# A change to a kernel

A Trainium2 kernel in raw Bass. Each change is traced through the code before it is run; then its result is given, and at the end why.

## The inputs

From the reference program:

~~~python
kernel_name = 'mk_dlrm_tower_d1_rec_r8_6ca9dd'
~~~

The reference program's inputs, by name, type and shape:

~~~text
r_dense_features: float32 [512, 128]
ids: int32 [512, 26]
tbl_0: float32 [1000, 128]
tbl_1: float32 [1250, 128]
tbl_2: float32 [125000, 128]
tbl_3: float32 [1000, 128]
tbl_4: float32 [1250, 128]
tbl_5: float32 [1250, 128]
tbl_6: float32 [1250, 128]
tbl_7: float32 [1250, 128]
tbl_8: float32 [1250, 128]
tbl_9: float32 [1250, 128]
tbl_10: float32 [1250, 128]
tbl_11: float32 [12500, 128]
tbl_12: float32 [1250, 128]
tbl_13: float32 [1250, 128]
tbl_14: float32 [1250, 128]
tbl_15: float32 [1000, 128]
tbl_16: float32 [1000, 128]
tbl_17: float32 [12500, 128]
tbl_18: float32 [12500, 128]
tbl_19: float32 [1000, 128]
tbl_20: float32 [1000, 128]
tbl_21: float32 [12500, 128]
tbl_22: float32 [12500, 128]
tbl_23: float32 [1250, 128]
tbl_24: float32 [12500, 128]
tbl_25: float32 [1000, 128]
W_top1: float32 [607, 512]
b_top1: float32 [512]
W_top2: float32 [512, 256]
b_top2: float32 [256]
W_top3: float32 [256, 1]
~~~

## The kernel

This version passes the check below.

~~~python
from contextlib import ExitStack
import concourse.bass as bass
from concourse import mybir
F32 = mybir.dt.float32
F32R = mybir.dt.float32r
F16 = mybir.dt.float16
I32 = mybir.dt.int32
ALU = mybir.AluOpType
ACT = mybir.ActivationFunctionType
P = 128
def dlrm_tower(nc, dense, ids, tables, W_top1, b_top1, W_top2, b_top2, W_top3, out):
    B, D = dense.shape
    T = len(tables)
    F = T + 1
    NT = B // P
    N1, N2 = W_top1.shape[1], W_top2.shape[1]
    C1, C2 = N1 // P, N2 // P
    M = F - 1
    PAIRS = F * (F - 1) // 2
    ZC = 3
    ZP = PAIRS // ZC
    GS = 16
    NG = P // GS
    TC = 8
    TV = 6
    small = [f for f in range(T) if tables[f].shape[0] <= TC * P and tables[f].shape[0] % TC == 0]
    TR = tables[small[0]].shape[0] // TC
    small = [f for f in small if tables[f].shape[0] == TR * TC][:6]
    K = len(small)
    small_slot = [T - 1 - f for f in small]
    turned = [r for r in range(1, F) if r not in small_slot] + [0]
    groups = [turned[n:n + 4] for n in range(0, len(turned), 4)]
    NX = len(groups)
    XD, XA = NX - NX // 2, NX // 2
    dense_group = next(g for g in range(NX) if F - 1 in groups[g])
    assert D == P and ZP * ZC == PAIRS and ZP <= P and GS * M <= 512 and N1 <= 512 and NT % 2 == 0
    assert K % 2 == 0 and K <= 6 and TR * TC <= 2048 and B <= 512 and 0 not in small_slot and dense_group % 2 == 0
    def runs(group):
        found = []
        for k, r in enumerate(group):
            if found and r == found[-1][0] + found[-1][2]:
                found[-1][2] += 1
            else:
                found.append([r, k, 1])
        return found
    def pair_start(f):
        return f * (F - 1) - f * (f - 1) // 2
    with ExitStack() as ctx:
        def sb(name, shape, dt=F32):
            return ctx.enter_context(nc.sbuf_tensor(name, shape, dt))
        def ps(name):
            return ctx.enter_context(nc.psum_tensor(name, [P, 512], F32))
        def sem(name):
            return ctx.enter_context(nc.semaphore(name))
        ident = sb("ident", [P, P])
        anti = sb("anti", [M, M])
        row_of = sb("row_of", [TR, TC])
        ids_sb = sb("ids_sb", [P, NT, T], I32)
        ids_f = sb("ids_f", [P, NT, K])
        ids_t = sb("ids_t", [K, B], F16)
        pick = sb("pick", [K, K, TR], F16)
        ids_wide = sb("ids_wide", [TR, K * B])
        table = sb("table", [TR, 2, TC * D])
        table_hi = sb("table_hi", [TR, 2, TC * D], F32R)
        table_lo = sb("table_lo", [TR, 2, TC * D], F32R)
        distance = sb("distance", [TR, 2, B])
        hot = sb("hot", [TR, 2, TC, B], F32R)
        small_rows = sb("small_rows", [D, K * B])
        rows = sb("rows", [P, 2, F, D])
        xt = sb("xt", [D, P, F])
        gram = sb("gram", [M, P, M])
        z = sb("z", [P, PAIRS])
        zt = sb("zt", [ZP, ZC, P])
        dense_t = sb("dense_t", [D, P])
        h1 = sb("h1", [P, C1, P])
        h2 = sb("h2", [P, C2, P])
        w1_first = sb("w1_first", [D, N1])
        w1_last = sb("w1_last", [D, N1])
        w1_dense = sb("w1_dense", [D, N1])
        w1_pairs = sb("w1_pairs", [ZP, ZC, N1])
        w2 = sb("w2", [P, C1, N2])
        w3 = sb("w3", [P, C2])
        b1 = sb("b1", [P, C1])
        b2 = sb("b2", [P, C2])
        y = sb("y", [1, B])
        x_bank = [ps("x_bank0"), ps("x_bank1")]
        g_bank = [ps("g_bank0"), ps("g_bank1")]
        z_bank = ps("z_bank")
        h_bank = [ps("h_bank0"), ps("h_bank1")]
        y_bank = ps("y_bank")
        spread_bank = [z_bank, y_bank, *h_bank, *x_bank]
        def h1_out(c):
            return h_bank[c % 2][:, c // 2 * P:c // 2 * P + P]
        h2_out = [h_bank[0][:, 3 * P:4 * P], z_bank[:, ZC * P:ZC * P + P]]
        assert C2 == 2 and C1 == 4 and ZC == 3
        ids_loaded = sem("ids_loaded")
        consts_cleared = sem("consts_cleared")
        consts_ready = sem("consts_ready")
        ids_float = sem("ids_float")
        ids_turned = sem("ids_turned")
        ids_t_ready = sem("ids_t_ready")
        ids_spread = sem("ids_spread")
        ids_wide_ready = sem("ids_wide_ready")
        table_loaded = [sem("table_loaded0"), sem("table_loaded1")]
        act_warm = sem("act_warm")
        hi_ready = sem("hi_ready")
        lo_ready = sem("lo_ready")
        distance_ready = sem("distance_ready")
        hot_ready_v = sem("hot_ready_v")
        hot_ready_s = sem("hot_ready_s")
        small_summed = sem("small_summed")
        small_copied = sem("small_copied")
        gathered = [[sem(f"gathered{p}_{g}") for g in range(NX)] for p in range(2)]
        dense_loaded = [sem("dense_loaded0"), sem("dense_loaded1")]
        w1_loaded = sem("w1_loaded")
        w1_dense_ready = sem("w1_dense_ready")
        weights_loaded = sem("weights_loaded")
        x_turned = sem("x_turned")
        x_ready = [sem("x_ready_v"), sem("x_ready_s")]
        small_placed = [sem("small_placed_v"), sem("small_placed_s")]
        dense_ready = sem("dense_ready")
        g_summed = sem("g_summed")
        g_copied = [sem("g_copied_v"), sem("g_copied_s")]
        z_turned = sem("z_turned")
        z_copied = sem("z_copied")
        zt_turned = sem("zt_turned")
        zt_copied = sem("zt_copied")
        h1_summed = [sem("h1_summed0"), sem("h1_summed1")]
        h1_ready = [sem("h1_ready_v"), sem("h1_ready_s")]
        h2_summed = [sem("h2_summed0"), sem("h2_summed1")]
        h2_ready = [sem("h2_ready_v"), sem("h2_ready_s")]
        y_summed = sem("y_summed")
        y_ready = sem("y_ready")
        y_stored = sem("y_stored")
        block = ctx.enter_context(nc.Block())
        @block.sync
        def _(sp):
            def load_table(i):
                sp.dma_start(table[:, i % 2, :], tables[small[i]].rearrange("(p c) d -> p (c d)", c=TC),
                             ).then_inc(table_loaded[i % 2], 16)
            def load_dense(t):
                sp.dma_start(rows[:, t % 2, F - 1, :], dense[t * P:t * P + P, :]).then_inc(dense_loaded[t % 2], 16)
            sp.dma_start(ids_sb[:], ids.rearrange("(t p) f -> p t f", p=P)).then_inc(ids_loaded, 16)
            load_table(0)
            load_table(1)
            load_dense(0)
            load_dense(1)
            sp.dma_start(w1_first[:], W_top1[0:D, :]).then_inc(w1_loaded, 16)
            sp.dma_start(w1_last[:], W_top1[D + PAIRS:D + PAIRS + D, :]).then_inc(w1_loaded, 16)
            for i in range(2, K):
                sp.wait_ge(hi_ready, i - 1)
                sp.wait_ge(lo_ready, i - 1)
                load_table(i)
                if i == 2:
                    sp.dma_start(w1_pairs[:], W_top1[D:D + PAIRS, :].rearrange("(c p) n -> p c n", c=ZC),
                                 ).then_inc(weights_loaded, 16)
                    sp.dma_start(w2[:], W_top2.rearrange("(c p) n -> p c n", c=C1)).then_inc(weights_loaded, 16)
                    with nc.allow_non_contiguous_dma(reason="columns of a few hundred words, once"):
                        sp.dma_start(b1[:], b_top1.rearrange("(c p) -> p c", c=C1)).then_inc(weights_loaded, 16)
                        sp.dma_start(b2[:], b_top2.rearrange("(c p) -> p c", c=C2)).then_inc(weights_loaded, 16)
                        sp.dma_start(w3[:], W_top3.rearrange("(c p) o -> p (c o)", c=C2),
                                     ).then_inc(weights_loaded, 16)
            for t in range(2, NT):
                sp.wait_ge(x_turned, NX * (t - 1))
                load_dense(t)
            sp.wait_ge(y_ready, 1)
            sp.dma_start(out.rearrange("n o -> o n"), y[:]).then_inc(y_stored, 16)
            sp.wait_ge(y_stored, 16)
        @block.gpsimd
        def _(pool):
            nc.gpsimd.memset(ident[:], 0.0).then_inc(consts_cleared, 1)
            nc.gpsimd.memset(anti[:], 0.0).then_inc(consts_cleared, 1)
            pool.wait_ge(consts_cleared, 2)
            nc.gpsimd.affine_select(out=ident[:], in_=ident[:], compare_op=ALU.not_equal, fill=1.0, base=0,
                                    pattern=[[-1, P]], channel_multiplier=1).then_inc(consts_ready, 1)
            nc.gpsimd.affine_select(out=anti[:], in_=anti[:], compare_op=ALU.not_equal, fill=1.0,
                                    base=-(M - 1), pattern=[[1, M]], channel_multiplier=1).then_inc(consts_ready, 1)
            nc.gpsimd.iota(row_of[:], pattern=[[1, TC]], base=0, channel_multiplier=TC,
                           allow_small_or_imprecise_dtypes=True).then_inc(consts_ready, 1)
            pool.wait_ge(ids_loaded, 16)
            for t in range(NT):
                if t >= 2:
                    pool.wait_ge(x_turned, NX * (t - 1))
                for g in range(NX):
                    for r in groups[g]:
                        if r < T:
                            pool.indirect_dma_start(
                                rows[:, t % 2, r, :], None, tables[T - 1 - r],
                                bass.IndirectOffsetOnAxis(ids_sb[:, t, T - 1 - r:T - r], 0),
                            ).then_inc(gathered[t % 2][g], 16)
        @block.tensor
        def _(pe):
            def spread_ids():
                pe.wait_ge(consts_ready, 3)
                pe.wait_ge(ids_float, 1)
                for t in range(NT):
                    mm = pe.transpose(x_bank[0][0:K, t * P:t * P + P], ids_f[:, t, :], ident[:])
                mm.then_inc(ids_turned, 1)
                pe.wait_ge(ids_t_ready, 1)
                for i in range(K):
                    pe.matmul(spread_bank[i][0:TR, 0:B], pick[:, i, :], ids_t[:], start=True,
                              stop=True).then_inc(ids_spread, 1)
            def look_up(i, q):
                pe.wait_ge(hi_ready, i + 1)
                if not isinstance(i, int) or i >= 2:
                    pe.wait_ge(small_copied, i - 1)
                for c in range(TC):
                    if c < TV:
                        pe.wait_ge(hot_ready_v, TV * i + c + 1)
                    else:
                        pe.wait_ge(hot_ready_s, (TC - TV) * i + c - TV + 1)
                    pe.matmul(g_bank[q][:, 0:B], table_hi[:, q, c * D:c * D + D], hot[:, q, c, :],
                              start=(c == 0), stop=False)
                pe.wait_ge(lo_ready, i + 1)
                for c in range(TC):
                    mm = pe.matmul(g_bank[q][:, 0:B], table_lo[:, q, c * D:c * D + D], hot[:, q, c, :],
                                   start=False, stop=(c == TC - 1))
                mm.then_inc(small_summed, 1)
            def turn_group(p, i, g):
                t = 2 * i + p
                n = sum(r < T for r in groups[g])
                pe.wait_ge(gathered[p][g], 16 * n * i + 16 * n)
                if g == dense_group:
                    pe.wait_ge(dense_loaded[p], 16 * i + 16)
                if g >= 2:
                    pe.wait_ge(x_ready[g % 2], (XD, XA)[g % 2] * t + g // 2)
                for k, r in enumerate(groups[g]):
                    mm = pe.transpose(x_bank[g % 2][:, k * P:k * P + P], rows[:, p, r, :], ident[:])
                mm.then_inc(x_turned, 1)
            def interact(p, i):
                t = 2 * i + p
                pe.wait_ge(small_placed[0], t + 1)
                pe.wait_ge(small_placed[1], t + 1)
                pe.wait_ge(x_ready[1], XA * t + XA)
                pe.wait_ge(x_ready[0], XD * t + XD)
                for g in range(NG):
                    if g >= 2:
                        pe.wait_ge(g_copied[g % 2], NG // 2 * t + g // 2)
                    for k in range(GS):
                        s = GS * g + k
                        mm = pe.matmul(g_bank[g % 2][0:M, k * M:k * M + M], xt[:, s, 0:M], xt[:, s, 1:F],
                                       start=True, stop=True)
                    mm.then_inc(g_summed, 1)
            def layer1_dense(p, i):
                t = 2 * i + p
                pe.wait_ge(dense_ready, t + 1)
                for c in range(C1):
                    if c == C1 - 1:
                        pe.wait_ge(g_copied[0], NG // 2 * t + NG // 2)
                        pe.wait_ge(g_copied[1], NG // 2 * t + NG // 2)
                    pe.matmul(h1_out(c), w1_dense[:, c * P:c * P + P], dense_t[:], start=(c < 2), stop=False,
                              skip_group_check=True)
            def pairs(p, i):
                for f in range(F - 1):
                    n = F - 1 - f
                    at = pair_start(f)
                    mm = pe.transpose(z_bank[:, at:at + n], gram[0:n, :, F - 2 - f], anti[0:n, M - n:M])
                mm.then_inc(z_turned, 1)
            def turn_pairs(p, i):
                t = 2 * i + p
                pe.wait_ge(z_copied, t + 1)
                for c in range(ZC):
                    mm = pe.transpose(z_bank[0:ZP, c * P:c * P + P], z[:, c * ZP:c * ZP + ZP], ident[:])
                mm.then_inc(zt_turned, 1)
            def layer1_pairs(p, i):
                t = 2 * i + p
                pe.wait_ge(zt_copied, t + 1)
                for bank in range(2):
                    for c in range(bank, C1, 2):
                        for k in range(ZC):
                            mm = pe.matmul(h1_out(c), w1_pairs[:, k, c * P:c * P + P], zt[:, k, :],
                                           start=False, stop=(k == ZC - 1), skip_group_check=True)
                    mm.then_inc(h1_summed[bank], 1)
            def layer2(p, i):
                t = 2 * i + p
                for half in range(2):
                    pe.wait_ge(h1_ready[half], t + 1)
                    for c in range(C2):
                        for k in range(half, C1, 2):
                            mm = pe.matmul(h2_out[c], w2[:, k, c * P:c * P + P], h1[:, k, :],
                                           start=(k == 0), stop=(k == C1 - 1))
                        if half == 1:
                            mm.then_inc(h2_summed[c], 1)
            def layer3(p, i):
                t = 2 * i + p
                pe.wait_ge(h2_ready[0], t + 1)
                pe.wait_ge(h2_ready[1], t + 1)
                for c in range(C2):
                    mm = pe.matmul(y_bank[0:1, bass.ts(t, P)], w3[:, c:c + 1], h2[:, c, :],
                                   start=(c == 0), stop=(c == C2 - 1))
                mm.then_inc(y_summed, 1)
            def finish_tile(p, i, between):
                layer1_dense(p, i)
                pairs(p, i)
                for step, gs in ((turn_pairs, (0,)), (layer1_pairs, (1,)), (layer2, (2,)), (layer3, (3,))):
                    if between:
                        for g in gs:
                            turn_group(1 - p, i, g)
                    step(p, i)
                if between:
                    for g in range(4, NX):
                        turn_group(1 - p, i, g)
            spread_ids()
            for i in range(2):
                look_up(i, i)
            with nc.tensor.Fori(1, K // 2) as u:
                for q in range(2):
                    look_up(2 * u + q, q)
            pe.wait_ge(ids_wide_ready, K)
            pe.wait_ge(small_copied, K)
            pe.wait_ge(w1_dense_ready, 1)
            pe.wait_ge(weights_loaded, 80)
            with nc.tensor.Fori(0, NT // 2) as i:
                for g in range(NX):
                    turn_group(0, i, g)
                interact(0, i)
                finish_tile(0, i, True)
                interact(1, i)
                finish_tile(1, i, False)
        def copy_group(eng_copy, g):
            for r, k, n in runs(groups[g]):
                op = eng_copy(
                    xt[:, :, r:r + n].rearrange("d s r -> d r s"),
                    x_bank[g % 2][:, k * P:(k + n) * P].rearrange("d (r s) -> d r s", r=n),
                )
            return op
        @block.vector
        def _(dve):
            dve.wait_ge(consts_ready, 3)
            for n in range(K):
                nc.vector.tensor_copy(pick[:, n, :], ident[0:K, n:n + 1].to_broadcast([K, TR]))
            dve.wait_ge(ids_loaded, 16)
            for f, n, m in runs(small):
                op = nc.vector.tensor_copy(ids_f[:, :, n:n + m], ids_sb[:, :, f:f + m])
            op.then_inc(ids_float, 1)
            dve.wait_ge(ids_turned, 1)
            nc.vector.tensor_copy(ids_t[:], x_bank[0][0:K, 0:B]).then_inc(ids_t_ready, 1)
            def split_and_mark(i, q):
                if not isinstance(i, int) or i >= 2:
                    dve.wait_ge(small_summed, i - 1)
                dve.wait_ge(ids_wide_ready, i + 1)
                for c in range(TV):
                    nc.vector.tensor_scalar(hot[:, q, c, :], ids_wide[:, bass.ts(i, B)], row_of[:, c:c + 1], None,
                                            ALU.is_equal).then_inc(hot_ready_v, 1)
                dve.wait_ge(hi_ready, i + 1)
                nc.vector.tensor_tensor(table_lo[:, q, :], table[:, q, :], table_hi[:, q, :].bitcast(F32),
                                        ALU.subtract).then_inc(lo_ready, 1)
            for i in range(2):
                split_and_mark(i, i)
            with nc.vector.Fori(1, K // 2) as u:
                for q in range(2):
                    split_and_mark(2 * u + q, q)
            dve.wait_ge(w1_loaded, 32)
            nc.vector.tensor_tensor(w1_dense[:], w1_first[:], w1_last[:], ALU.add).then_inc(w1_dense_ready, 1)
            dve.wait_ge(small_copied, K)
            dve.wait_ge(weights_loaded, 80)
            def place(t, g):
                dve.wait_ge(x_turned, NX * t + g + 1)
                copy_group(nc.vector.tensor_copy, g).then_inc(x_ready[0], 1)
                if g == 0:
                    for n in range(0, K, 2):
                        op = nc.vector.tensor_copy(xt[:, :, small_slot[n]], small_rows[:, bass.ds(n * B + P * t, P)])
                    op.then_inc(small_placed[0], 1)
            def keep_products(t):
                for g in range(0, NG, 2):
                    dve.wait_ge(g_summed, NG * t + g + 1)
                    nc.vector.tensor_copy(gram[:, GS * g:GS * g + GS, :],
                                          g_bank[0][0:M, 0:GS * M].rearrange("r (s f) -> r s f", f=M),
                                          ).then_inc(g_copied[0], 1)
            def finish_tile(t, between):
                dve.wait_ge(z_turned, t + 1)
                nc.vector.tensor_copy(z[:], z_bank[:, 0:PAIRS]).then_inc(z_copied, 1)
                if between:
                    place(t + 1, 0)
                dve.wait_ge(h1_summed[0], t + 1)
                for c in range(0, C1, 2):
                    op = nc.vector.tensor_scalar(h1[:, c, :], h1_out(c), b1[:, c:c + 1], 0.0, ALU.add, ALU.max)
                op.then_inc(h1_ready[0], 1)
                if between:
                    place(t + 1, 2)
                dve.wait_ge(h2_summed[0], t + 1)
                nc.vector.tensor_scalar(h2[:, 0, :], h2_out[0], b2[:, 0:1], 0.0, ALU.add,
                                        ALU.max).then_inc(h2_ready[0], 1)
                if between:
                    for g in range(4, NX, 2):
                        place(t + 1, g)
            with nc.vector.Fori(0, NT // 2) as i:
                for g in range(0, NX, 2):
                    place(2 * i, g)
                keep_products(2 * i)
                finish_tile(2 * i, True)
                keep_products(2 * i + 1)
                finish_tile(2 * i + 1, False)
            dve.wait_ge(y_summed, NT)
            nc.vector.tensor_copy(y[:], y_bank[0:1, 0:B]).then_inc(y_ready, 1)
        @block.scalar
        def _(act):
            def widen_and_split(i, q):
                act.wait_ge(table_loaded[q], 16 * (i // 2) + 16 if isinstance(i, int) else 8 * i - 8 * q + 16)
                if not isinstance(i, int) or i >= 2:
                    act.wait_ge(small_summed, i - 1)
                nc.scalar.copy(table_hi[:, q, :], table[:, q, :]).then_inc(hi_ready, 1)
                act.wait_ge(ids_wide_ready, i + 1)
                for c in range(TV, TC):
                    nc.scalar.activation(distance[:, c % 2, :], ids_wide[:, bass.ts(i, B)], ACT.Abs,
                                         bias=row_of[:, c:c + 1], scale=-1.0).then_inc(distance_ready, 1)
                    act.wait_ge(distance_ready, (TC - TV) * i + c - TV + 1)
                    nc.scalar.activation(hot[:, q, c, :], distance[:, c % 2, :], ACT.Relu, bias=1.0,
                                         scale=-1.0).then_inc(hot_ready_s, 1)
            def copy_small(i, q):
                act.wait_ge(small_summed, i + 1)
                nc.scalar.copy(small_rows[:, bass.ts(i, B)], g_bank[q][:, 0:B]).then_inc(small_copied, 1)
            def widen(i):
                act.wait_ge(ids_spread, i + 1)
                nc.scalar.copy(ids_wide[:, i * B:i * B + B], spread_bank[i][0:TR, 0:B]).then_inc(ids_wide_ready, 1)
            act.wait_ge(consts_ready, 3)
            nc.scalar.activation(distance[:, 0, 0:TC], row_of[:], ACT.Abs).then_inc(act_warm, 1)
            act.wait_ge(act_warm, 1)
            widen(0)
            widen_and_split(0, 0)
            widen(1)
            widen_and_split(1, 1)
            copy_small(0, 0)
            for i in range(2, K):
                widen(i)
            with nc.scalar.Fori(1, K // 2) as u:
                for q in range(2):
                    widen_and_split(2 * u + q, q)
                    copy_small(2 * u + q - 1, 1 - q)
            copy_small(K - 1, 1)
            act.wait_ge(weights_loaded, 80)
            def place(t, g):
                act.wait_ge(x_turned, NX * t + g + 1)
                copy_group(nc.scalar.copy, g).then_inc(x_ready[1], 1)
                if g == 1:
                    for n in range(1, K, 2):
                        op = nc.scalar.copy(xt[:, :, small_slot[n]], small_rows[:, bass.ds(n * B + P * t, P)])
                    op.then_inc(small_placed[1], 1)
            def keep_products(t):
                act.wait_ge(x_ready[0], XD * t + dense_group // 2 + 1)
                nc.scalar.copy(dense_t[:], xt[:, :, F - 1]).then_inc(dense_ready, 1)
                for g in range(1, NG, 2):
                    act.wait_ge(g_summed, NG * t + g + 1)
                    nc.scalar.copy(gram[:, GS * g:GS * g + GS, :],
                                   g_bank[1][0:M, 0:GS * M].rearrange("r (s f) -> r s f", f=M),
                                   ).then_inc(g_copied[1], 1)
            def finish_tile(t, between):
                act.wait_ge(zt_turned, t + 1)
                nc.scalar.copy(zt[:], z_bank[0:ZP, 0:ZC * P].rearrange("r (c s) -> r c s", c=ZC)).then_inc(zt_copied, 1)
                if between:
                    place(t + 1, 1)
                act.wait_ge(h1_summed[1], t + 1)
                for c in range(1, C1, 2):
                    op = nc.scalar.activation(h1[:, c, :], h1_out(c), ACT.Relu, bias=b1[:, c:c + 1])
                op.then_inc(h1_ready[1], 1)
                act.wait_ge(h2_summed[1], t + 1)
                nc.scalar.activation(h2[:, 1, :], h2_out[1], ACT.Relu, bias=b2[:, 1:2]).then_inc(h2_ready[1], 1)
                if between:
                    for g in range(3, NX, 2):
                        place(t + 1, g)
            with nc.scalar.Fori(0, NT // 2) as i:
                for g in range(1, NX, 2):
                    place(2 * i, g)
                keep_products(2 * i)
                finish_tile(2 * i, True)
                keep_products(2 * i + 1)
                finish_tile(2 * i + 1, False)
def kernel(**inputs):
    import numpy as np
    import concourse.bacc as bacc
    from concourse import mybir as _mybir
    from concourse.bass_utils import run_bass_kernel_spmd
    nc = bacc.Bacc("TRN2", target_bir_lowering=False, num_devices=1)
    arrays, args = {}, {}
    for name, value in inputs.items():
        a = np.ascontiguousarray(value)
        arrays[f"in_{name}"] = a
        args[name] = nc.dram_tensor(f"in_{name}", a.shape, _mybir.dt.from_np(a.dtype), kind="ExternalInput").ap()
    samples = inputs["r_dense_features"].shape[0]
    out = nc.dram_tensor("out_y", (samples, 1), _mybir.dt.float32, kind="ExternalOutput").ap()
    tables = [args[f"tbl_{f}"] for f in range(inputs["ids"].shape[1])]
    dlrm_tower(nc, args["r_dense_features"], args["ids"], tables, args["W_top1"], args["b_top1"],
               args["W_top2"], args["b_top2"], args["W_top3"], out)
    r = run_bass_kernel_spmd(nc, [arrays], core_ids=[0])
    return r.results[0]["out_y"]
~~~

## The check

Each version is built for the chip and then run in the instruction-level simulator with its race detector on. The run must end, and the outputs must be finite and agree with the reference within bounds. A version can fail by a data race, a semaphore race, a deadlock, NaN or inf, wrong values, a read of memory that it has not written, or a refusal by the build. The simulator fills memory that was never written with NaN and refuses most reads of bytes that still belong to an earlier tile. The race detector takes semaphore waits and drains, with what follows from them, as order. Queue order serves between TensorE's matmuls and transposes, except in the row-tile case below; on another engine it does not order a compute instruction's write after an earlier compute instruction's read, whatever the distance. It also counts as data races, when nothing orders them, two engines on one PSUM bank and 32-partition quadrant, reads included; two matmuls from different row tiles of one tiling mode into one bank and quadrant; and two Pool instructions in which different Q7 cores both read or both write the same 16 partitions, the cores being counted from each operand's start partition. A wait on an engine's compute instruction covers its earlier compute instructions. Most reads of SBUF or PSUM bytes last written under another tensor's name are refused, padding included.

## Change 1, to the kernel above

~~~diff
--- before.py
+++ after.py
@@ -35,6 +35,7 @@
     dense_group = next(g for g in range(NX) if F - 1 in groups[g])
     assert D == P and ZP * ZC == PAIRS and ZP <= P and GS * M <= 512 and N1 <= 512 and NT % 2 == 0
     assert K % 2 == 0 and K <= 6 and TR * TC <= 2048 and B <= 512 and 0 not in small_slot and dense_group % 2 == 0
+    first_groups = [[], [0], [1], [2], [3], [4, 5]]
     def runs(group):
         found = []
         for k, r in enumerate(group):
@@ -202,7 +203,7 @@
                               stop=True).then_inc(ids_spread, 1)
             def look_up(i, q):
                 pe.wait_ge(hi_ready, i + 1)
-                if not isinstance(i, int) or i >= 2:
+                if i >= 2:
                     pe.wait_ge(small_copied, i - 1)
                 for c in range(TC):
                     if c < TV:
@@ -295,28 +296,25 @@
                 for step, gs in ((turn_pairs, (0,)), (layer1_pairs, (1,)), (layer2, (2,)), (layer3, (3,))):
                     if between:
                         for g in gs:
-                            turn_group(1 - p, i, g)
+                            turn_group(1 - p, i + p, g)
                     step(p, i)
                 if between:
                     for g in range(4, NX):
-                        turn_group(1 - p, i, g)
+                        turn_group(1 - p, i + p, g)
             spread_ids()
-            for i in range(2):
-                look_up(i, i)
-            with nc.tensor.Fori(1, K // 2) as u:
-                for q in range(2):
-                    look_up(2 * u + q, q)
-            pe.wait_ge(ids_wide_ready, K)
+            for i in range(K):
+                look_up(i, i % 2)
+                if i == 1:
+                    pe.wait_ge(ids_wide_ready, K)
+                for g in first_groups[i]:
+                    turn_group(0, 0, g)
             pe.wait_ge(small_copied, K)
-            pe.wait_ge(w1_dense_ready, 1)
-            pe.wait_ge(weights_loaded, 80)
-            with nc.tensor.Fori(0, NT // 2) as i:
-                for g in range(NX):
-                    turn_group(0, i, g)
-                interact(0, i)
-                finish_tile(0, i, True)
-                interact(1, i)
-                finish_tile(1, i, False)
+            for t in range(NT):
+                interact(t % 2, t // 2)
+                if t == 0:
+                    pe.wait_ge(w1_dense_ready, 1)
+                    pe.wait_ge(weights_loaded, 80)
+                finish_tile(t % 2, t // 2, t + 1 < NT)
         def copy_group(eng_copy, g):
             for r, k, n in runs(groups[g]):
                 op = eng_copy(
@@ -336,7 +334,7 @@
             dve.wait_ge(ids_turned, 1)
             nc.vector.tensor_copy(ids_t[:], x_bank[0][0:K, 0:B]).then_inc(ids_t_ready, 1)
             def split_and_mark(i, q):
-                if not isinstance(i, int) or i >= 2:
+                if i >= 2:
                     dve.wait_ge(small_summed, i - 1)
                 dve.wait_ge(ids_wide_ready, i + 1)
                 for c in range(TV):
@@ -345,22 +343,16 @@
                 dve.wait_ge(hi_ready, i + 1)
                 nc.vector.tensor_tensor(table_lo[:, q, :], table[:, q, :], table_hi[:, q, :].bitcast(F32),
                                         ALU.subtract).then_inc(lo_ready, 1)
-            for i in range(2):
-                split_and_mark(i, i)
-            with nc.vector.Fori(1, K // 2) as u:
-                for q in range(2):
-                    split_and_mark(2 * u + q, q)
-            dve.wait_ge(w1_loaded, 32)
-            nc.vector.tensor_tensor(w1_dense[:], w1_first[:], w1_last[:], ALU.add).then_inc(w1_dense_ready, 1)
-            dve.wait_ge(small_copied, K)
-            dve.wait_ge(weights_loaded, 80)
             def place(t, g):
                 dve.wait_ge(x_turned, NX * t + g + 1)
                 copy_group(nc.vector.tensor_copy, g).then_inc(x_ready[0], 1)
-                if g == 0:
-                    for n in range(0, K, 2):
-                        op = nc.vector.tensor_copy(xt[:, :, small_slot[n]], small_rows[:, bass.ds(n * B + P * t, P)])
-                    op.then_inc(small_placed[0], 1)
+                if g == 0 and t > 0:
+                    place_small(t)
+            def place_small(t):
+                dve.wait_ge(small_copied, K)
+                for n in range(0, K, 2):
+                    op = nc.vector.tensor_copy(xt[:, :, small_slot[n]], small_rows[:, n * B + P * t:n * B + P * t + P])
+                op.then_inc(small_placed[0], 1)
             def keep_products(t):
                 for g in range(0, NG, 2):
                     dve.wait_ge(g_summed, NG * t + g + 1)
@@ -384,20 +376,28 @@
                 if between:
                     for g in range(4, NX, 2):
                         place(t + 1, g)
-            with nc.vector.Fori(0, NT // 2) as i:
-                for g in range(0, NX, 2):
-                    place(2 * i, g)
-                keep_products(2 * i)
-                finish_tile(2 * i, True)
-                keep_products(2 * i + 1)
-                finish_tile(2 * i + 1, False)
+            for i in range(K):
+                split_and_mark(i, i % 2)
+                for g in first_groups[i - 1] if i else []:
+                    if g % 2 == 0:
+                        place(0, g)
+            for g in first_groups[K - 1]:
+                if g % 2 == 0:
+                    place(0, g)
+            place_small(0)
+            dve.wait_ge(w1_loaded, 32)
+            nc.vector.tensor_tensor(w1_dense[:], w1_first[:], w1_last[:], ALU.add).then_inc(w1_dense_ready, 1)
+            dve.wait_ge(weights_loaded, 80)
+            for t in range(NT):
+                keep_products(t)
+                finish_tile(t, t + 1 < NT)
             dve.wait_ge(y_summed, NT)
             nc.vector.tensor_copy(y[:], y_bank[0:1, 0:B]).then_inc(y_ready, 1)
         @block.scalar
         def _(act):
             def widen_and_split(i, q):
-                act.wait_ge(table_loaded[q], 16 * (i // 2) + 16 if isinstance(i, int) else 8 * i - 8 * q + 16)
-                if not isinstance(i, int) or i >= 2:
+                act.wait_ge(table_loaded[q], 16 * (i // 2) + 16)
+                if i >= 2:
                     act.wait_ge(small_summed, i - 1)
                 nc.scalar.copy(table_hi[:, q, :], table[:, q, :]).then_inc(hi_ready, 1)
                 act.wait_ge(ids_wide_ready, i + 1)
@@ -423,19 +423,15 @@
             copy_small(0, 0)
             for i in range(2, K):
                 widen(i)
-            with nc.scalar.Fori(1, K // 2) as u:
-                for q in range(2):
-                    widen_and_split(2 * u + q, q)
-                    copy_small(2 * u + q - 1, 1 - q)
-            copy_small(K - 1, 1)
-            act.wait_ge(weights_loaded, 80)
             def place(t, g):
                 act.wait_ge(x_turned, NX * t + g + 1)
                 copy_group(nc.scalar.copy, g).then_inc(x_ready[1], 1)
-                if g == 1:
-                    for n in range(1, K, 2):
-                        op = nc.scalar.copy(xt[:, :, small_slot[n]], small_rows[:, bass.ds(n * B + P * t, P)])
-                    op.then_inc(small_placed[1], 1)
+                if g == 1 and t > 0:
+                    place_small(t)
+            def place_small(t):
+                for n in range(1, K, 2):
+                    op = nc.scalar.copy(xt[:, :, small_slot[n]], small_rows[:, n * B + P * t:n * B + P * t + P])
+                op.then_inc(small_placed[1], 1)
             def keep_products(t):
                 act.wait_ge(x_ready[0], XD * t + dense_group // 2 + 1)
                 nc.scalar.copy(dense_t[:], xt[:, :, F - 1]).then_inc(dense_ready, 1)
@@ -458,13 +454,18 @@
                 if between:
                     for g in range(3, NX, 2):
                         place(t + 1, g)
-            with nc.scalar.Fori(0, NT // 2) as i:
-                for g in range(1, NX, 2):
-                    place(2 * i, g)
-                keep_products(2 * i)
-                finish_tile(2 * i, True)
-                keep_products(2 * i + 1)
-                finish_tile(2 * i + 1, False)
+            for i in range(2, K + 1):
+                if i < K:
+                    widen_and_split(i, i % 2)
+                copy_small(i - 1, 1 - i % 2)
+                for g in first_groups[i - 1]:
+                    if g % 2:
+                        place(0, g)
+            place_small(0)
+            act.wait_ge(weights_loaded, 80)
+            for t in range(NT):
+                keep_products(t)
+                finish_tile(t, t + 1 < NT)
 def kernel(**inputs):
     import numpy as np
     import concourse.bacc as bacc
~~~

### Trace

1. The hunks in order.
- `first_groups` is a new table that names x-groups of tile 0 per look-up.
- `look_up`, `split_and_mark` and `widen_and_split` now take integers only.
- `finish_tile` on PE turns groups with `i + p`.
- PE loops are unrolled, and tile 0's `turn_group` calls (x_bank, x_turned) sit between look-ups (g_bank). The waits `small_copied, K`, `w1_dense_ready` and `weights_loaded` move.
- DVE: `place` is split into `place` and `place_small`. It is interleaved with `split_and_mark`, and `w1_dense` is computed later.
- ACT has the same interleaving. Its `place_small` writes xt from small_rows.

2. Sizes. The printed code does not give the input shapes. The asserts (PAIRS a multiple of 3, ZP <= 128, GS * M <= 512) fit F = 27: PAIRS 351, ZP 117, M 26. With K = 6, `turned` has 20 + 1 entries, so NX = 6 and XD = XA = 3. `first_groups` has six entries and names groups 0 to 5, which fits. Slot 26 stands at index 19, so dense_group = 4, and group 5 is [0].

3. Tile numbers. In `turn_group(1 - p, i + p, g)` the inner t is 2(i+p) + 1 - p = 2i + p + 1. From tile 0 this gives 1; from tile 1 (p=1, i=0) it gives p=0, i=1, t=2; from the last tile it is disabled by `t + 1 < NT`. The gathered threshold 16*n*i + 16*n for t=2 is 32n, and pool issues the second batch after its wait for x_turned >= 6. The numbers agree.

4. Do the three queues deadlock in the first phase? PE runs L0 L1 G0 L2 G1 L3 G2 L4 G3 L5 G4 G5. DVE runs S0 S1 S2 P0 S3 S4 P2 S5 P4. ACT runs W0 W1 C0, widen 2..5, W2 C1 W3 C2 P1 W4 C3 W5 C4 P3 C5 P5.
- G2 needs `x_ready[0]` 1, from P0. P0 needs x_turned 1, from G0 after L1, and S2 needs small_summed 1.
- L4 needs small_copied 3 (C2) and W4, which follows P1. P1 needs x_turned 2, from G1 after L2.
- G3 needs x_ready[1] 1, from P1.
- G4 needs x_ready[0] 2, from P2, which needs x_turned 3, from G2.
- G5 needs x_ready[1] 2, from P3, which needs x_turned 4, from G3.
Every edge points backwards, so there is no cycle. SP's weight loads wait only for hi_ready and lo_ready 1.

5. Does G0 overwrite ids spread in x_bank? widen(4) and widen(5) read x_bank[0] and x_bank[1]. `if i == 1: pe.wait_ge(ids_wide_ready, K)` stands before G0, which closes it. Later reuse of each x_bank is guarded by the x_ready wait for g >= 2, and for g = 0, 1 of the next tile by interact's waits for 3t+3 on both semaphores.

6. g_bank: L_i waits for small_copied >= i-1, so C(i-2) has read its bank. The first interact follows `pe.wait_ge(small_copied, K)`. Between tiles, layer1_dense waits for both g_copied counts (8t+8). No bank conflict arises.

7. xt reuse: place(t+1, 0) waits for x_turned 6(t+1)+1, and that transpose follows interact(t) on PE, where the Trainium skill's tensor page states that matmuls complete in program order. DVE overwrites slot 26 in place(t+1, 4). ACT's read of it for dense_t is covered, since PE waited for dense_ready t+1 before turning. dense_t itself is rewritten after x_ready[0] 3(t+1)+3, behind layer1_dense(t). z, gram and zt are rewritten only after g_summed, z_turned or zt_turned of the next tile. h_bank and z_bank columns are free, because layer3 waits for both h2_ready counts.

8. w1_dense and weights: PE waits for both before finish_tile(0); interact needs neither. DVE waits for w1_loaded 32 and weights_loaded 80 before b1, and ACT also waits for 80 before its tiles. The moved waits are all present.

9. small_rows on DVE: `place_small` opens with `dve.wait_ge(small_copied, K)`, so n = 0, 2, 4 are read after all of ACT's writes.

10. small_rows on ACT: what orders C5 before `place_small(0)`? ACT writes with `nc.scalar.copy(small_rows[:, bass.ts(i, B)], ...).then_inc(small_copied, 1)`. In the pass i = 6 it runs copy_small(5, 1), then place(0, 5), then place_small(0), which reads n = 1, 3, 5. The read for n = 5 covers small_rows columns 5B..5B+127, the very bytes of C5. ACT's `place_small` has no wait of its own. Could the x_turned wait in between carry the order?

11. place(0, 5) waits for x_turned >= 6, raised by G5. Before G5, PE has waited for small_copied >= 4 in L5 (C0..C3), for hot_ready_s 12 and hi_ready 6 (W5), and for x_ready[1] >= 2 in G5 itself, which is P3. P3 comes after C4, so C4 is covered. C5 comes after P3 and nothing PE observed depends on it. PE's own `pe.wait_ge(small_copied, K)` now comes after G5. In the earlier version it came before any turning, so every x_turned wait on ACT implied all six copies; that chain is gone for C5 only.

12. Does ACT's queue order suffice instead? Three ACT copies (place group 5, n=1, n=3) lie between. The Trainium skill's vector page reports that a same-engine read after write without a semaphore can be stale, a ScalarE accumulator output used by the next instruction included, and that an intervening DVE instruction removed it in measurement. That speaks of silicon at small distance. The check counts semaphore waits and drains as order, and grants queue order to TensorE only. C5 and the n = 5 read have neither. For n = 1 and 3, C1 and C3 are covered by step 11. The tile 1 read is ordered, since PE has by then waited for small_copied 6 before turning.

13. Weighing. Counts, tile numbers, banks and values all agree, and the in-order simulator would likely give right numbers. The one unordered pair is ACT's write of small_rows block 5 against ACT's read of it in place_small(0), and it is present on every schedule. The forecast is a data race. The remaining doubt is whether the detector lets a same-engine read after write pass at a distance of several instructions.

Verdict before the run: it fails with a data race (chance of passing: 27 in 100).

### Result

The version failed with a data race.

~~~text
RaceCondition: Single-core race (core 0)
READ(small_rows) without proper synchronization with prior op WRITE(small_rows) which is Activation instruction #46, but this READ is only synchronized with Activation instructions through #45.
Prior Instruction I-1731 : ACT TensorCopy wait:S[small_summed]>=6 out=[dt.float32@small_rows_set+2560:[[3072, 128], [1, 512]]] in=[dt.float32@g_bank1_set:[[512, 128], [1, 512]]]  update:S[small_copied]++1
Current Instruction I-1736 : ACT TensorCopy out=[dt.float32@xt_set+5:[[3456, 128], [27, 128]]] in=[dt.float32@small_rows_set+2560:[[3072, 128], [1, 128]]]  update:S[small_placed_s]++1
~~~

## Trying a fix

Steps 10 and 11 found this fault. Instruction I-1731 is C5, the write of small_rows block 5 at offset 2560 (5 * 512), Activation #46; I-1736 is the n = 5 read in `place_small(0)`, synchronized only through #45. A wait for all K `small_copied` increments must precede ACT's reads, as on DVE.

~~~diff
--- before.py
+++ after.py
@@ -430,4 +430,5 @@
                     place_small(t)
             def place_small(t):
+                act.wait_ge(small_copied, K)
                 for n in range(1, K, 2):
                     op = nc.scalar.copy(xt[:, :, small_slot[n]], small_rows[:, n * B + P * t:n * B + P * t + P])
~~~

The new `act.wait_ge(small_copied, K)` counts six increments, all from ACT copies issued before `place_small(0)`, so it orders C5 before the n = 5 read and cannot deadlock. In later tiles it is already satisfied. The remaining risk is a second fault in the unrolled tiles that the first one hid, such as a reuse of xt, dense_t or a PSUM bank; the trace's steps 5 to 8 find those ordered. Chance of passing: 85 in 100.

The patched version passed the check.

The pass confirms that the missing order on `small_copied` was the whole failure; the patched version was not run on a chip. The added wait cures the fault. At `place_small(0)` it also holds the n = 1 and n = 3 reads until the last small copy completes. In later tiles it is already met, so a wait placed only before the call `place_small(0)` would do too; that placement was not run.

## Why change 1 failed

The rule that decides the case is the check's own: queue order serves only between TensorE instructions, so an ACT read of bytes that ACT wrote needs a wait or drain that covers the write. Before the change PE ran `pe.wait_ge(small_copied, K)` before any `turn_group`, so every x_turned wait implied all six copies.

Whether a chip is harmed is unclear. The Trainium skill's Vector engine page shows stale same-engine reads for adjacent operations and, for VectorE, one intervening operation removing them. Here three copies stand between.

The trace in hindsight. The forecast before the first run was right. Steps 10 and 11 decided it, and they hold.

Step 6 is false in "both g_copied counts (8t+8)": `NG` is 128 // 16 = 8, and the wait is `NG // 2 * t + NG // 2`, which is 4t+4 on each. Its conclusion about the banks holds.

Step 2 took the sizes from the asserts and a fit. The message bears them out: the xt step of 27 gives F = 27, and a small_rows row of 3072 with a 512-wide block gives K = 6 and B = 512.

The doubt in step 13, whether distance excuses a same-engine read after write, is settled for the checker: three copies between do not. The trace named no second fault, and the patched version showed none.

To carry over. When a change moves work ahead of a wait on another engine, recount what each later cross-engine wait still implies about the engine's own earlier writes. On any engine but TensorE, a read of bytes that the same engine wrote needs a wait or a drain that covers that write, directly or through a chain of waits over other engines.
